# A change to a kernel

A Trainium2 kernel in raw Bass. Each change is traced through the code before it is run; then its result is given, and at the end why.

## The inputs

From the reference program:

~~~python
kernel_name = 'mk_xattn_ffn_d2_seqx_r8_36dc61'
~~~

The reference program's inputs, by name, type and shape:

~~~text
x: float32 [4, 256, 256]
ctx_512: float32 [4, 256, 64]
L0_xattn_Wq: float32 [64, 64]
L0_xattn_Wk: float32 [64, 64]
L0_xattn_gamma_raw: float32 []
L0_ffn_norm1_w: float32 [256]
L0_ffn_norm2_w: float32 [256]
L0_ffn_wq: float32 [256, 2048]
L0_ffn_wk: float32 [256, 512]
L0_ffn_wv: float32 [256, 512]
L0_ffn_wo: float32 [2048, 256]
L0_ffn_gate_w: float32 [256, 8]
L0_ffn_w1: float32 [8, 256, 512]
L0_ffn_w3: float32 [8, 256, 512]
L0_ffn_w2: float32 [8, 512, 256]
L1_ffn_ln1_w: float32 [256]
L1_ffn_wq: float32 [256, 2048]
L1_ffn_wk: float32 [256, 512]
L1_ffn_wv: float32 [256, 512]
L1_ffn_wo: float32 [2048, 256]
L1_ffn_ln2_w: float32 [256]
L1_ffn_gate_w: float32 [256, 8]
L1_ffn_w1: float32 [8, 256, 1024]
L1_ffn_w2: float32 [8, 1024, 256]
L1_ffn_w3: float32 [8, 256, 1024]
~~~

## The kernel

This version passes the check below. Parts that the changes do not touch are left out, as marked.

~~~python
from contextlib import ExitStack
import numpy as np
import concourse.bass as bass
from concourse import mybir
F32 = mybir.dt.float32
I32 = mybir.dt.int32
U32 = mybir.dt.uint32
BF16 = mybir.dt.bfloat16
F32R = mybir.dt.float32r
ALU = mybir.AluOpType
ACT = mybir.ActivationFunctionType
AX_X = mybir.AxisListType.X
P = 128
NB, S, D = 4, 256, 256
# ... lines 15 to 17 left out
TS = S // P
EPS = 1e-5
TOPK_SIM = int(S * 0.3)
ROUNDS = -(-TOPK_SIM // 8)
GH, GD = 4, 16
XKV, XG, XD = 8, 4, 8
# ... lines 24 to 32 left out
XW = D + 1
NXS = (NE + 1) * NB * S // P
QW, KW = 2048, 512
OB = QW // P
WK0, WV0, WO0 = KB * QW, KB * (QW + KW), KB * (QW + 2 * KW)
WA = WO0 + OB * D
# ... lines 39 to 55 stand in the diff
W_N, W_G, W_GAM, W_END = 0, 8, 40, 41
def constants():
    c = np.zeros((P, C_END), np.float32)
    c[:, C_ID:C_ID + P] = np.eye(P)
    c[:, C_TRI:C_TRI + P] = np.triu(np.ones((P, P)), 1)
    c[:, C_ONE:C_ONE + P] = 1.0
# ... lines 62 to 75 left out
    c[:, C_HALF:C_HALF + 2 * NT] = -0.5
# ... lines 77 to 81 left out
    for p, at in enumerate(PIECES):
        sp.dma_start(g["wraw"][:, at:at + PIECE], g["wa_in"][layer][:, at:at + PIECE]).then_inc(g["wa_loaded"][p], 16)
def tile_stats(nc, g, source, tile):
    at = slice(tile, tile + 1) if isinstance(tile, int) else bass.ds(tile, 1)
    return nc.vector.bn_stats(g["stat"][:, at, :].rearrange("p o s -> p (o s)"),
                              g[source][:, at, :].rearrange("p o d -> p (o d)"))
class Norm:
    def __init__(self, nc, g, sem, tag, source, mode, weight=None, banks=()):
        self.nc, self.g, self.source, self.mode, self.weight, self.banks = nc, g, source, mode, weight, banks
        self.steps = sem(f"{tag}_steps")
        self.powed = sem(f"{tag}_powed")
        if mode != "ln":
            self.turned = sem(f"{tag}_turned")
            self.in_yt = sem(f"{tag}_in_yt")
        self.first = NT + {"ln": 1, "rms": 3, "ln+rms": 4}[mode]
        self.scaled = self.first + {"ln": 1, "rms": 0, "ln+rms": 3}[mode]
        self.end = self.scaled + NT
        if mode == "ln+rms":
            self.kept = sem(f"{tag}_kept")
    def rows(self, tile):
        return self.scaled + tile + 1
    def pool(self, pool):
        qd, con, nc = self.g["qd"], self.g["con"], self.nc
        n = 2 if self.mode == "ln+rms" else 1
        pool.wait_ge(self.steps, self.first)
        nc.gpsimd.tensor_tensor(qd[:, 2:2 + n, :], qd[:, 0:n, :],
                                con[:, C_HALF:C_HALF + n * NT].rearrange("p (n t) -> p n t", n=n),
                                ALU.pow).then_inc(self.powed, 1)
    def vector(self, dve):
        nc, g, mode, steps = self.nc, self.g, self.mode, self.steps
        mv, qd, xn, src = (g[k] for k in ("mv", "qd", "xn", self.source))
        mean, var, n = mv[:, :, 0], mv[:, :, 1], NT
        for t in range(NT):
            nc.vector.bn_aggr(mv[:, t, :], g["stat"][:, t, :]).then_inc(steps, 1)
        dve.wait_ge(steps, n)
        if mode == "rms":
            nc.vector.tensor_tensor(qd[:, 6, :], mean, mean, ALU.mult).then_inc(steps, 1)
            dve.wait_ge(steps, n + 1)
            nc.vector.tensor_tensor(qd[:, 7, :], qd[:, 6, :], var, ALU.add).then_inc(steps, 1)
            dve.wait_ge(steps, n + 2)
            nc.vector.tensor_scalar(qd[:, 0, :], qd[:, 7, :], EPS, None, ALU.add).then_inc(steps, 1)
        else:
            nc.vector.tensor_scalar(qd[:, 0, :], var, EPS, None, ALU.add).then_inc(steps, 1)
        if mode == "ln+rms":
            dve.wait_ge(steps, n + 1)
            nc.vector.reciprocal(qd[:, 6, :], qd[:, 0, :]).then_inc(steps, 1)
            dve.wait_ge(steps, n + 2)
            nc.vector.tensor_tensor(qd[:, 7, :], qd[:, 6, :], var, ALU.mult).then_inc(steps, 1)
            dve.wait_ge(steps, n + 3)
            nc.vector.tensor_scalar(qd[:, 1, :], qd[:, 7, :], EPS, None, ALU.add).then_inc(steps, 1)
        dve.wait_ge(self.powed, 1)
        n = self.first
        if mode == "ln":
            nc.vector.scalar_tensor_tensor(out=qd[:, 5, :], in0=mean, scalar=-1.0, in1=qd[:, 2, :],
                                           op0=ALU.mult, op1=ALU.mult).then_inc(steps, 1)
            scale, shift = 2, 5
        elif mode == "ln+rms":
            nc.vector.tensor_tensor(qd[:, 4, :], qd[:, 2, :], qd[:, 3, :], ALU.mult).then_inc(steps, 1)
            nc.vector.scalar_tensor_tensor(out=qd[:, 6, :], in0=mean, scalar=-1.0, in1=qd[:, 2, :],
                                           op0=ALU.mult, op1=ALU.mult).then_inc(steps, 1)
            dve.wait_ge(steps, n + 1)
            nc.vector.scalar_tensor_tensor(out=qd[:, 5, :], in0=mean, scalar=-1.0, in1=qd[:, 4, :],
# ... lines 144 to 148 left out
        for t in range(NT):
            if shift is None:
                nc.vector.tensor_scalar(xn[:, t, :], src[:, t, :], qd[:, scale, t:t + 1], None, ALU.mult).then_inc(steps, 1)
            else:
                nc.vector.tensor_scalar(xn[:, t, :], src[:, t, :], qd[:, scale, t:t + 1], qd[:, shift, t:t + 1],
                                        ALU.mult, ALU.add).then_inc(steps, 1)
    def tensor(self, pe):
        for q in range(NT // 4):
            pe.wait_ge(self.steps, self.rows(4 * q + 3))
            for k in range(KB):
                for j in range(4):
                    mm = self.nc.tensor.transpose(self.g["bank"][self.banks[q * KB + k]][:, j * P:(j + 1) * P],
                                                  self.g["xn"][:, 4 * q + j, k * P:(k + 1) * P],
                                                  self.g["con"][:, C_ID:C_ID + P])
# ... lines 163 to 179 left out
Y_AT = 5
class Ring:
    def __init__(self, lay):
        self.number = {}
        for t in range(-1, NB * lay.units + Y_AT + 3):
# ... lines 185 to 200 stand in the diff
                if at == Y_AT:
                    self.place("Y", c)
                if at == Y_AT + 1:
# ... lines 204 to 209 stand in the diff
    def place(self, *job):
        self.number[job] = len(self.number)
    def bank(self, *job):
        return self.number[job] % 2
    def uses(self, *job):
        return self.number[job] // 2
    def take(self, *job):
        return sorted(self.number[j] for j in self.number if j[0] in "KQ").index(self.number[job])
def high_weights(g, first, n):
    if first >= WO0:
        return g["whi_o"][:, first - WO0:first - WO0 + n]
    return g["whi_qkv"][:, first:first + n]
def split_high(nc, g, act, n, p):
    act.wait_ge(g["wa_loaded"][p], 16 * (n + 1))
    at = slice(PIECES[p], PIECES[p] + PIECE)
    nc.scalar.activation(high_weights(g, PIECES[p], PIECE), g["wraw"][:, at], ACT.Copy).then_inc(g["w_hi"], 1)
def split_low(nc, g, engine, n, p):
    engine.wait_ge(g["w_hi"], n * len(PIECES) + p + 1)
    at = slice(PIECES[p], PIECES[p] + PIECE)
    engine.tensor_tensor(g["wlo"][:, at], g["wraw"][:, at], high_weights(g, PIECES[p], PIECE).bitcast(F32), ALU.subtract).then_inc(g["w_lo"][p], 1)
def front_phase(nc, g, sem, scratch, lay):
    x, y, con, sm, bank, mv, wgt = (g[k] for k in ("x", "y", "con", "sm", "bank", "mv", "wgt"))
    ident = con[:, C_ID:C_ID + P]
    tag, hd, U, KU = f"a{lay.n}", lay.hd, lay.units, lay.kunits
    G = NB * U
    group = lay.heads // lay.kv
    HB = 2 * hd // P
    W = 3 * P
    TERMS = ((0, 0), (0, 1), (1, 0))
    PARTS = [(0, P, C_MASK + P), (P, 2 * P, C_MASK)]
    ring = Ring(lay)
# ... lines 241 to 247 stand in the diff
    v = [scratch(f"{tag}_v{i}", [P, TS, KW]) for i in range(2)]
    qT = [scratch(f"{tag}_qT{i}", [P, HB, S]) for i in range(3)]
    rot = [scratch(f"{tag}_rot{i}", [P, 2, S]) for i in range(2)] if lay.rope else None
    pr = [scratch(f"{tag}_p{i}", [P, 2, W]) for i in range(3)]
    prT = [scratch(f"{tag}_pT{i}", [P, 2, W]) for i in range(2)]
# ... lines 253 to 256 left out
    if lay.n == 0:
# ... lines 258 to 264 left out
        top = scratch("g_top", [P, TS, ROUNDS, 8])
# ... lines 266 to 275 left out
        qk_mm = sem("g_qk_mm")
        qk_sb = sem("g_qk_sb")
        sim_mm = sem("g_sim_mm")
        sim_sb = sem("g_sim_sb")
        sig_sb = sem("g_sig_sb")
# ... lines 281 to 287 stand in the diff
    junk = scratch(f"{tag}_junk", [P, D])
    ms = scratch(f"{tag}_ms", [P, NT])
    ms1 = scratch(f"{tag}_ms1", [P, NT])
    r3 = scratch(f"{tag}_r3", [P, NT])
    logit = scratch(f"{tag}_logit", [P, NT, NE])
# ... lines 293 to 327 left out
    means = sem(f"{tag}_means")
    chain = sem(f"{tag}_chain")
# ... lines 330 to 336 left out
    roped = sem(f"{tag}_roped") if lay.rope else None
# ... lines 338 to 351 left out
    PIECE_Q, PIECE_O = 3, 5
    CH = 10
    def ready(*job):
        if lay.rope:
            return roped, ring.take(*job) + 1
        return q_free[ring.bank(*job)], ring.uses(*job) + 1
    with nc.Block() as block:
        @block.sync
        def _(sp):
            if lay.n == 0:
# ... lines 362 to 365 left out
                sp.dma_start(con[:], g["const_in"]).then_inc(con_in, 16)
# ... lines 367 to 371 left out
            sp.wait_ge(q_full[ring.bank("Q", G - 1)], ring.uses("Q", G - 1) + 1)
# ... lines 373 to 376 left out
        def _(pe):
            def enter(*job):
                if ring.uses(*job):
                    pe.wait_ge(q_free[ring.bank(*job)], ring.uses(*job))
                return psQ[ring.bank(*job)]
# ... lines 382 to 398 left out
            def ranks(b):
                ps = enter("R", b)
                pe.wait_ge(pick2, PICK2 * (b + 1))
                tri, ones = con[:, C_TRI:C_TRI + P], con[:, C_ONE:C_ONE + P]
# ... lines 403 to 419 left out
            def turn_graph(b):
                ps = enter("A", b)
                pe.wait_ge(pick, PICKS * (b + 1))
# ... lines 423 to 426 left out
                mm.then_inc(q_full[ring.bank("A", b)], 1)
            def turn_rows(b):
                ps = enter("X", b)
# ... lines 430 to 433 left out
                mm.then_inc(q_full[ring.bank("X", b)], 1)
            def project(job, b, columns, first):
                ps = enter(*job)
                pe.wait_ge(yb_lo, b + 1)
                pe.wait_ge(q_free[ring.bank("X", b)], ring.uses("X", b) + 1)
                pe.wait_ge(g["w_lo"][0], lay.n + 1)
                if first == 0:
                    for p in range(1, PIECE_Q):
                        pe.wait_ge(g["w_lo"][p], lay.n + 1)
                for i in range(columns // P):
                    for k in range(KB):
                        at = (WK0 + k * KW if job[0] == "K" else k * QW) + first + i * P
# ... lines 446 to 448 left out
                mm.then_inc(q_full[ring.bank(*job)], 1)
            def keys(b, n):
                project(("K", b, n), b, 2 * hd, 2 * n * hd)
            def queries(u):
                project(("Q", u), u // U, 2 * hd, 2 * (u % U) * hd)
            def value_rows(b, t):
                ps = enter("V", b, t)
                for k in range(KB):
                    for wp, xp in TERMS:
                        mm = nc.tensor.matmul(ps[:], yb[b % 2][xp][:, k, t * P:(t + 1) * P],
                                              weights(wp, WV0 + k * KW, KW),
                                              start=(k == 0 and wp + xp == 0), stop=(k == KB - 1 and wp == 1))
                mm.then_inc(q_full[ring.bank("V", b, t)], 1)
            def scores(u):
                pe.wait_ge(*ready("Q", u))
                if u % U % group == 0:
                    pe.wait_ge(*ready("K", u // U, u % U // group))
                for i in range(2):
                    if u >= 1:
                        pe.wait_ge(s_rd, 4 * u - 2 + 2 * i)
                    kv = (2 * (u % U) + i) // group
                    keysT = kT[u // U % 2]
                    for r, (c0, n, _) in enumerate(PARTS):
                        if hd == P:
                            lhs, rhs = qT[u % 3][:, i, r * P:(r + 1) * P], keysT[:, kv, 0:n]
                        else:
                            half = slice(i * hd, (i + 1) * hd)
                            lhs, rhs = qT[u % 3][half, 0, r * P:(r + 1) * P], keysT[half, kv, 0:n]
# ... lines 477 to 486 left out
            def values(u):
                b = u // U
                pe.wait_ge(t_sb, 2 * (u + 1))
                if u % U == 0:
                    for t in range(TS):
                        pe.wait_ge(q_free[ring.bank("V", b, t)], ring.uses("V", b, t) + 1)
                if u >= 1:
                    pe.wait_ge(o_lo, u)
                if hd == P:
                    kv = 2 * (u % U) // group
                    nc.tensor.matmul(psO[:], v[b % 2][:, 0, kv * hd:(kv + 1) * hd], prT[u % 2][:, :, 0:2 * P],
                                     start=True, stop=False)
                    nc.tensor.matmul(psO[:].rearrange("p (i s) -> p i s", i=2)[:, :, P:2 * P], v[b % 2][:, 1, kv * hd:(kv + 1) * hd],
                                     prT[u % 2][:, :, 2 * P:3 * P], start=False, stop=True).then_inc(o_mm, 1)
                    return
                for i in range(2):
                    kv = (2 * (u % U) + i) // group
                    o = psO[i * hd:(i + 1) * hd, 0:S]
                    nc.tensor.matmul(o, v[b % 2][:, 0, kv * hd:(kv + 1) * hd], prT[u % 2][:, i, 0:2 * P], start=True, stop=False)
                    mm = nc.tensor.matmul(o[:, P:2 * P], v[b % 2][:, 1, kv * hd:(kv + 1) * hd], prT[u % 2][:, i, 2 * P:3 * P],
                                          start=False, stop=True)
                mm.then_inc(o_mm, 1)
            def output(u):
                b, at = divmod(u, U)
                pe.wait_ge(o_lo, u + 1)
                if at == 0:
                    if b >= 1:
                        pe.wait_ge(w_rd, b)
                    for p in range(PIECE_Q, PIECE_O):
# ... lines 516 to 521 left out
                                                  weights(wp, WO0 + c * D, D),
                                                  start=(c == 0 and t == 0 and wp + xp == 0),
                                                  stop=(c == OB - 1 and wp == 1), skip_group_check=True)
                mm.then_inc(out_mm, 1)
            if lay.n == 0:
                similarities()
# ... lines 528 to 537 stand in the diff
                if u < G:
# ... lines 539 to 555 stand in the diff
                    if at == Y_AT:
                        turn_output(c)
                    if at == Y_AT + 1:
                        logits(c)
                    if at == Y_AT + 2:
# ... lines 561 to 568 left out
        def _(act):
            def normalize(b):
                act.wait_ge(chain, CH * (b + 1))
                for t in range(TS):
                    if b >= 1:
                        act.wait_ge(q_full[ring.bank("X", b - 1)], ring.uses("X", b - 1) + 1)
                    nc.scalar.activation(xr[:, t, :], x[:, b * TS + t, :], ACT.Identity, scale=coef[:, 6, t:t + 1],
                                         bias=coef[:, 8, t:t + 1]).then_inc(rows, 1)
                for t in range(TS):
                    nc.scalar.activation(y[:, b * TS + t, :], x[:, b * TS + t, :], ACT.Identity, scale=coef[:, 1, t:t + 1],
                                         bias=coef[:, 7, t:t + 1]).then_inc(kept, 1)
            def features(b):
                act.wait_ge(q_full[ring.bank("X", b)], ring.uses("X", b) + 1)
                if b >= 2:
                    act.wait_ge(q_full[ring.bank("Q", (b - 1) * U - 1)], ring.uses("Q", (b - 1) * U - 1) + 1)
                for k in range(KB):
                    w = W_N + 2 * lay.n * KB + k
                    nc.scalar.activation(yb[b % 2][0][:, k, :], psQ[ring.bank("X", b)][:, k * S:(k + 1) * S], ACT.Copy,
                                         scale=sm[:, w:w + 1]).then_inc(yb_hi, 1)
            def value_rows(b, t):
                j = ring.bank("V", b, t)
                act.wait_ge(q_full[j], ring.uses("V", b, t) + 1)
                if b >= 2 and t == 0:
                    act.wait_ge(o_mm, U * (b - 1))
                nc.scalar.activation(v[b % 2][:, t, :], psQ[j][:], ACT.Copy).then_inc(q_free[j], 1)
# ... lines 594 to 657 left out
            if lay.n == 0:
                graph_start()
                for p in range(PIECE_Q):
                    split_high(nc, g, act, 0, p)
                blend(0)
                for p in range(PIECE_Q, PIECE_O):
                    split_high(nc, g, act, 0, p)
            if lay.n == 1:
                for p in range(PIECE_Q):
# ... lines 667 to 690 stand in the diff
                if 3 <= u < G + 3:
                    high_output(u - 3)
                for c in range(NB):
                    at = u - (c + 1) * U
                    if at == Y_AT - 1:
# ... lines 696 to 702 left out
        def dest(job):
            if job[0] == "Q":
                return qT[job[1] % 3][:]
            return kT[job[1] % 2][:, 2 * job[2]:2 * job[2] + 2, :]
        @block.gpsimd
        def _(pool):
            half = con[:, C_HALF:C_HALF + TS]
            def coefficients(b):
                mean, var = mv[:, b * TS:(b + 1) * TS, 0], mv[:, b * TS:(b + 1) * TS, 1]
                c = [coef[:, i, :] for i in range(10)]
                done = b * CH
                pool.wait_ge(means, TS * (b + 1))
                if b >= 1:
                    pool.wait_ge(kept, TS * b)
                    pool.wait_ge(rows, TS * b)
                nc.gpsimd.tensor_scalar(c[0], var, EPS, None, ALU.add).then_inc(chain, 1)
                nc.gpsimd.tensor_scalar(c[9], mean, -1.0, None, ALU.mult).then_inc(chain, 1)
                pool.wait_ge(chain, done + 2)
                nc.gpsimd.tensor_tensor(c[1], c[0], half, ALU.pow).then_inc(chain, 1)
                pool.wait_ge(chain, done + 3)
                nc.gpsimd.tensor_tensor(c[2], c[1], c[1], ALU.mult).then_inc(chain, 1)
                pool.wait_ge(chain, done + 4)
                nc.gpsimd.tensor_tensor(c[3], c[2], var, ALU.mult).then_inc(chain, 1)
                pool.wait_ge(chain, done + 5)
                nc.gpsimd.tensor_scalar(c[4], c[3], EPS, None, ALU.add).then_inc(chain, 1)
                pool.wait_ge(chain, done + 6)
                nc.gpsimd.tensor_tensor(c[5], c[4], half, ALU.pow).then_inc(chain, 1)
                pool.wait_ge(chain, done + 7)
                nc.gpsimd.tensor_tensor(c[6], c[1], c[5], ALU.mult).then_inc(chain, 1)
                pool.wait_ge(chain, done + 8)
                nc.gpsimd.tensor_tensor(c[7], c[9], c[1], ALU.mult).then_inc(chain, 1)
                nc.gpsimd.tensor_tensor(c[8], c[9], c[6], ALU.mult).then_inc(chain, 1)
# ... lines 735 to 740 left out
            def rope(*job):
                if lay.rope:
                    m = ring.take(*job)
                    pool.wait_ge(taken, 2 * (m + 1))
                    pool.wait_ge(q_free[ring.bank(*job)], ring.uses(*job) + 1)
                    nc.gpsimd.tensor_tensor(dest(job), dest(job), rot[m % 2], ALU.add).then_inc(roped, 1)
            def mean_squares(b):
                at = slice(b * TS, (b + 1) * TS)
                pool.wait_ge(squared, TS * (b + 1))
                nc.gpsimd.tensor_scalar(ms1[:, at], ms[:, at], 1.0 / D, EPS, ALU.mult, ALU.add).then_inc(rms, 1)
                pool.wait_ge(rms, 2 * b + 1)
                nc.gpsimd.tensor_tensor(r3[:, at], ms1[:, at], half, ALU.pow).then_inc(rms, 1)
            def send(b):
                if b >= 1:
                    pool.wait_ge(sent, b * 2 * TS * 16)
                for k in range(2):
                    first = C_TOK + k * NT + b * TS
                    nc.gpsimd.tensor_copy(xd[k][:, :, D:XW], con[:, first:first + TS].rearrange("p (t o) -> p t o", o=1)
# ... lines 759 to 770 left out
            if lay.n == 0:
                pool.wait_ge(con_in, 16)
                nc.gpsimd.memset(zero[:, 0:D], 0.0).then_inc(zeroed, 1)
                nc.gpsimd.tensor_copy(zero[:, D:XW], con[:, C_DUM:C_DUM + 1]).then_inc(zeroed, 1)
                pool.wait_ge(stats, 2 * NT + 1)
# ... lines 776 to 787 stand in the diff
                if 1 <= u < G + 1:
# ... lines 789 to 802 stand in the diff
                    if at == Y_AT:
                        mean_squares(c)
                    if at == Y_AT + 2:
                        send(c)
        @block.vector
        def _(dve):
            cos = con[:, C_COS:C_COS + S].rearrange("p (o s) -> p o s", o=1)
            sin = con[:, C_SIN:C_SIN + S].rearrange("p (o s) -> p o s", o=1)
            def row_stats():
# ... lines 812 to 818 left out
                nc.vector.tensor_scalar(gq[:, 0, :], gmv[:, :, 1], EPS, None, ALU.add).then_inc(stats, 1)
            def row_scales():
                dve.wait_ge(gate, 1)
                nc.vector.tensor_scalar(gam[:, 1:2], gam[:, 0:1], -1.0, 1.0, ALU.mult, ALU.add).then_inc(stats, 1)
# ... lines 823 to 829 left out
                nc.vector.tensor_scalar(gq[:, 4, :], gq[:, 2, :], 1.0, None, ALU.add).then_inc(stats, 1)
            def rounds(b, first, end):
                for r in range(first, end):
                    source = sim[:, b, :] if r == 0 else left[b % 2]
                    n = b * PICKS + 2 * TS * r
                    if r == 0:
                        dve.wait_ge(sim_sb, b + 1)
                    for t in range(TS):
                        if n + t >= 2:
                            dve.wait_ge(pick, n + t - 1)
                        nc.vector.max(top[:, t, r, :], source[:, t * S:(t + 1) * S]).then_inc(pick, 1)
                    if r == ROUNDS - 1:
                        return
                    for t in range(TS):
                        dve.wait_ge(pick, n + TS + t - 1)
                        nc.vector.match_replace(left[b % 2][:, t * S:(t + 1) * S], top[:, t, r, :], source[:, t * S:(t + 1) * S],
                                                NEG).then_inc(pick, 1)
            def threshold(b):
                last = (TOPK_SIM - 1) % 8
                n = b * PICKS + 2 * TS * ROUNDS - TS
                dve.wait_ge(sig_sb, b + 1)
                for t in range(TS):
                    dve.wait_ge(pick, n + t - 1)
                    at = slice(t * S, (t + 1) * S)
                    nc.vector.scalar_tensor_tensor(out=left[b % 2][:, at], in0=sim[:, b, at],
                                                   scalar=top[:, t, ROUNDS - 1, last:last + 1], in1=sig[:, b, at],
                                                   op0=ALU.is_ge, op1=ALU.mult).then_inc(pick, 1)
            def mix(b):
                j = ring.bank("A", b)
                dve.wait_ge(q_full[j], ring.uses("A", b) + 1)
                dve.wait_ge(blended, TS * (b + 1))
                xb = x[:, b * TS:(b + 1) * TS, :].rearrange("p t d -> p (t d)")
                nc.vector.scalar_tensor_tensor(out=xg, in0=psQ[j][:], scalar=gam[:, 2:3], in1=xg,
                                               op0=ALU.mult, op1=ALU.add).then_inc(q_free[j], 1)
                dve.wait_ge(q_free[j], ring.uses("A", b) + 1)
                nc.vector.scalar_tensor_tensor(out=xb, in0=left[b % 2], scalar=gam[:, 2:3], in1=xg,
                                               op0=ALU.mult, op1=ALU.add).then_inc(mixed, 1)
                dve.wait_ge(mixed, MIX * b + 1)
                for t in range(TS):
                    tile_stats(nc, g, "x", b * TS + t).then_inc(mixed, 1)
            def graph_rounds(u):
# ... lines 871 to 886 stand in the diff
                    w = W_N + 2 * lay.n * KB + k
                    dve.wait_ge(yb_hi, KB * (b + 1))
                    lo = nc.vector.scalar_tensor_tensor(out=yb[b % 2][1][:, k, :], in0=psQ[j][:, k * S:(k + 1) * S],
                                                        scalar=sm[:, w:w + 1], in1=yb[b % 2][0][:, k, :].bitcast(F32),
                                                        op0=ALU.mult, op1=ALU.subtract)
                    lo.then_inc(q_free[j] if k == KB - 1 else yb_lo, 1)
            def take(*job):
                j = ring.bank(*job)
                dve.wait_ge(q_full[j], ring.uses(*job) + 1)
                if job[0] == "Q" and job[1] >= 3:
                    dve.wait_ge(s_mm, 2 * (job[1] - 2))
                if job[0] == "K" and job[1] >= 2:
                    dve.wait_ge(s_mm, 2 * U * (job[1] - 1))
                if lay.rope:
                    m, h = ring.take(*job), P // 2
                    ps = psQ[j][:].rearrange("p (i s) -> p i s", i=2)
                    if m >= 2:
                        dve.wait_ge(roped, m - 1)
                    nc.vector.tensor_tensor(dest(job), ps, cos.to_broadcast([P, 2, S]), ALU.mult).then_inc(taken, 1)
                    nc.vector.tensor_tensor(rot[m % 2][0:h], ps[h:P], sin[h:P].to_broadcast([h, 2, S]), ALU.mult).then_inc(taken, 1)
                    nc.vector.tensor_tensor(rot[m % 2][h:P], ps[0:h], sin[0:h].to_broadcast([h, 2, S]),
                                            ALU.mult).then_inc(q_free[j], 1)
                elif job[0] == "Q":
                    nc.vector.tensor_copy(qT[job[1] % 3][:, 0, :], psQ[j][:, 0:S]).then_inc(q_free[j], 1)
                else:
                    for i in range(2):
                        for half in range(2):
                            cp = nc.vector.tensor_copy(kT[job[1] % 2][half * hd:(half + 1) * hd, 2 * job[2] + i, :],
                                                       psQ[j][i * hd:(i + 1) * hd, 0:S])
                    cp.then_inc(q_free[j], 1)
            def maxima(u):
                for i in range(2):
# ... lines 919 to 924 left out
                    for r, (c0, n, m) in enumerate(PARTS):
                        k = 2 * i + r
                        nc.vector.tensor_tensor_reduce(pr[u % 3][:, i, c0:c0 + n], psS[i][:, c0:c0 + n],
                                                       con[:, m:m + n], -lay.scale, 3.0e38, ALU.add, ALU.min,
                                                       nmax[u % 3][:, k:k + 1]).then_inc(s_rd, 1)
            def invert(u):
# ... lines 931 to 933 left out
                nc.vector.reciprocal(rinv[u % 3][:], total[u % 3][:]).then_inc(inv, 1)
# ... lines 935 to 937 left out
            def add_output(b):
                dve.wait_ge(kept, TS * (b + 1))
                dve.wait_ge(out_mm, U * (b + 1))
                yt = y[:, b * TS:(b + 1) * TS, :].rearrange("p t d -> p (t d)")
                nc.vector.tensor_tensor(yt, yt, psW[:], ALU.add).then_inc(w_rd, 1)
            def top_two(b):
# ... lines 944 to 956 left out
                iota = con[:, C_IOTA:C_IOTA + NE].rearrange("p (o e) -> p o e", o=1).to_broadcast([P, TS, NE])
# ... lines 958 to 961 left out
                nc.vector.tensor_tensor(both[:, at, :], hot[0][:, at, :], hot[1][:, at, :], ALU.add).then_inc(pick2, 1)
                if b == 0:
                    dve.wait_ge(cleared, 1)
                for i in range(TS):
                    t = b * TS + i
                    dve.wait_ge(pick2, n + 8 + i)
                    nc.vector.tensor_tensor(held[:, t + 1, :], held[:, t, :], both[:, t, :], ALU.add).then_inc(pick2, 1)
            def places(b):
                j, at = ring.bank("R", b), slice(b * TS, (b + 1) * TS)
                dve.wait_ge(q_full[j], ring.uses("R", b) + 1)
                base = con[:, C_EROW:C_EROW + NE].rearrange("p (o e) -> p o e", o=1).to_broadcast([P, TS, NE])
                nc.vector.tensor_tensor(pos, psQ[j][:, 0:TS * NE].rearrange("p (t e) -> p t e", t=TS), base, ALU.add).then_inc(q_free[j], 1)
# ... lines 974 to 977 left out
                nc.vector.tensor_reduce(slotf, mine, AX_X, ALU.add).then_inc(placed, 1)
                dve.wait_ge(placed, 3 * (b + 1))
                nc.vector.tensor_copy(slot[:, b, :], slotf).then_inc(slot_ok, 1)
            def slots():
# ... lines 982 to 987 left out
                thr = con[0:1, C_THR:C_THR + NT].rearrange("p (o k) -> p o k", o=1).to_broadcast([1, NE, NT])
                iota = con[0:1, C_TILE:C_TILE + NSLOT]
# ... lines 990 to 992 left out
                then(nc.vector.tensor_reduce(tiles, fills, AX_X, ALU.add))
                then(nc.vector.tensor_tensor_scan(end, con[0:1, C_ONE:C_ONE + NE], tiles, 0.0, ALU.mult, ALU.add))
# ... lines 995 to 998 left out
                then(nc.vector.tensor_reduce(expert, passed, AX_X, ALU.add))
                then(nc.vector.tensor_reduce(begun, skipped, AX_X, ALU.add))
                then(nc.vector.tensor_tensor(begun, iota, begun, ALU.subtract))
                then(nc.vector.scalar_tensor_tensor(out=tile_row, in0=expert, scalar=float(NB * S // P), in1=begun, op0=ALU.mult, op1=ALU.add))
# ... lines 1003 to 1009 left out
                then(nc.vector.tensor_scalar(gap[:, 2, :], wgt[:, 2, :], 1.0, None, ALU.add))
                then(nc.vector.reciprocal(wgt[:, 0, :], gap[:, 2, :]))
# ... lines 1012 to 1014 left out
            if lay.n == 0:
                row_stats()
                rounds(0, 0, 2)
                row_scales()
                rounds(0, 2, ROUNDS)
                threshold(0)
# ... lines 1021 to 1037 stand in the diff
                    low_output(u - 4)
                if b >= 1 and at == 4:
                    add_output(b - 1)
                if u < G:
                    maxima(u)
                if 1 <= u < G + 1:
# ... lines 1044 to 1059 stand in the diff
                    if at == Y_AT + 1:
                        top_two(c)
                    if at == Y_AT + 2:
                        places(c)
                if lay.n == 0:
                    graph_rounds(u)
            slots()
def key_rows(nc, g, sem, scratch):
    con = g["con"]
# ... lines 1069 to 1090 left out
    def vector(dve, n):
        b = n // 2
        mask = con[:, C_M2:C_M2 + 1] if n % 2 else con[:, C_M1:C_M1 + 1]
        dve.wait_ge(rounded, n + 1)
        nc.vector.scalar_tensor_tensor(out=part[b % 2] if n % 2 else rep[b % 2], in0=part[b % 2], scalar=mask, in1=rep[b % 2],
                                       op0=ALU.mult, op1=ALU.add).then_inc(left, 1)
    return fetch, store, scalar, vector
def expert_phase(nc, g, sem, scratch, lay):
    con, sm, bank, ring, acc, x, y, wgt = (g[k] for k in ("con", "sm", "bank", "ring", "rows", "x", "y", "wgt"))
    tag, NS, C = f"e{lay.n}", lay.steps, lay.chunks
    ident = con[:, C_ID:C_ID + P]
# ... lines 1102 to 1128 left out
    with nc.Block() as block:
        @block.sync
        def _(sp):
            first = [sp.value_load(g["src"][0:1, t:t + 1], min_val=0, max_val=(NXS - 1) * P) for t in range(2)]
            sp.wait_ge(g["sent"][lay.n], NB * 2 * TS * 16)
            for t in range(NSLOT):
                r = first[t] if t < 2 else sp.value_load(g["src"][0:1, t:t + 1], min_val=0, max_val=(NXS - 1) * P)
# ... lines 1136 to 1160 left out
        def _(pool):
            for q in range(NT // 2):
                both = slice(2 * q, 2 * q + 2)
                nc.gpsimd.tensor_tensor(x[:, both, :], x[:, both, :], y[:, both, :], ALU.add).then_inc(summed, 1)
# ... lines 1165 to 1222 left out
        def _(act):
# ... lines 1224 to 1234 left out
            def take(s):
                act.wait_ge(hidt_mm, s + 1)
                if s >= 2:
                    act.wait_ge(dn_mm, s - 1)
                nc.scalar.activation(hidT[s % 2].rearrange("p k t -> p (k t)"), psT[s % 2][:, 0:CF], ACT.Copy).then_inc(hidt_sb, 1)
            take_rows(0)
            take_rows(1)
            for s in range(NS + 1):
# ... lines 1243 to 1246 left out
                if s >= 1:
                    take(s - 1)
# ... lines 1249 to 1251 left out
        def _(dve):
# ... lines 1253 to 1257 left out
            def gather(s):
# ... lines 1259 to 1264 left out
                nc.vector.tensor_tensor(acc[:, t, 0:D], acc[:, t, 0:D], psD[s % 2][:, 0:D], ALU.add).then_inc(added, 1)
            for s in range(NS + 2):
                if s < NS:
                    hide(s)
                if s == NSLOT:
# ... lines 1270 to 1272 left out
                    nc.vector.scalar_tensor_tensor(out=spare, in0=ids, scalar=float(2 * NB * S), in1=con[:, C_TILE:C_TILE + NSLOT],
                                                   op0=ALU.is_ge, op1=ALU.mult).then_inc(home_ok, 1)
                    dve.wait_ge(home_ok, 1)
                    nc.vector.scalar_tensor_tensor(out=home, in0=spare, scalar=float(P), in1=ids,
                                                   op0=ALU.mult, op1=ALU.add).then_inc(home_ok, 1)
# ... lines 1278 to 1282 left out
            for q in range(NT // 2):
                for k in range(2):
                    dve.wait_ge(got[k][q], 16 * (lay.n + 1))
                    for t in (2 * q, 2 * q + 1):
                        if k:
                            dve.wait_ge(mixed, 4 * q + 1 + t % 2)
                        nc.vector.scalar_tensor_tensor(out=x[:, t, :], in0=planes[k][:, t, :], scalar=wgt[:, k, t:t + 1],
                                                       in1=x[:, t, :], op0=ALU.mult, op1=ALU.add).then_inc(mixed, 1)
# ... lines 1291 to 1294 left out
def cross_phase(nc, g, sem, scratch):
    con, bank, x, xn, keys = (g[k] for k in ("con", "bank", "x", "xn", "keys_dram"))
# ... lines 1297 to 1305 left out
    add = [scratch(f"x_add{i}", [P, 8 * TS, XD]) for i in range(2)]
# ... lines 1307 to 1351 left out
    with nc.Block() as block:
        @block.sync
        def _(sp):
            sp.dma_start(tok, g["ctx_tok_in"]).then_inc(loaded, 16)
            def fill(w, tiles, keys):
                sp.dma_start(xslot[:, w], xq[:, tiles, 2 * XG * w:2 * XG * (w + 1), :].rearrange("p t h c -> p t (h c)")
                             ).then_inc(slot_in[w], 16)
                sp.dma_start(kslot[:, 2 * w:2 * w + 2, :], keys).then_inc(slot_in[w], 16)
            sp.wait_ge(blank, 1)
            for b in range(2):
                sp.wait_ge(split, 4 if b == 0 else 4 * NB)
                sp.wait_ge(spread, 2 if b == 0 else 2 * NB)
                if b == 0:
                    for w in range(PAIRS):
                        fill(w, slice(0, TS), keys[0, :, 2 * w:2 * w + 2, :])
                    load_pieces(sp, g, 1)
            with sp.Fori(1, NB) as b:
                for w in range(PAIRS):
                    sp.wait_ge(p_mm, b * (4 * XKV) + 4 * (2 * w + 2 - XKV))
                    fill(w, bass.ds(b * TS, TS), keys[bass.ds(b, 1), :, 2 * w:2 * w + 2, :].rearrange("o p h t -> (o p) h t"))
        @block.gpsimd
        def _(pool):
# ... lines 1374 to 1378 left out
            one = con[:, C_ONE:C_ONE + TS * XG].rearrange("p (t g) -> p t g", t=TS)
# ... lines 1380 to 1398 left out
        def _(dve):
            nc.vector.tensor_copy(ident, con[:, C_ID:C_ID + P]).then_inc(vals_ok, 1)
# ... lines 1401 to 1418 left out
            def step(b, j):
# ... lines 1420 to 1441 left out
                if at and at[1] % 2 == 0:
# ... lines 1443 to 1447 left out
                    nc.vector.reciprocal(r, o[:, :, XD:XV]).then_inc(fin, 1)
                    dve.wait_ge(fin, p * FIN + 1)
                    nc.vector.tensor_tensor(add[w % 2], o[:, :, 0:XD], r.to_broadcast([P, 8 * TS, XD]),
                                            ALU.mult).then_inc(fin, 1)
                    dve.wait_ge(fin, p * FIN + 2)
                    for t in range(TS):
                        tile = slice(c * TS + t, c * TS + t + 1) if isinstance(c, int) else bass.ds(c * TS + t, 1)
                        xt = x[:, tile, 8 * XD * w:8 * XD * (w + 1)].rearrange("p o (k h c) -> p (o h) k c", k=2, h=2)
                        nc.vector.tensor_tensor(xt, xt, add[w % 2][:, 8 * t:8 * t + 8].rearrange("p (h k e) d -> p h k (e d)", h=2, k=2),
                                                ALU.add).then_inc(fin, 1)
# ... lines 1458 to 1502 left out
        def _(pe):
            def step(b, j):
# ... lines 1505 to 1508 left out
                for at, base in ((plain, 0), (shifted, 2 * S)):
# ... lines 1510 to 1512 left out
                    if at is plain and u % 2 == 0:
                        pe.wait_ge(slot_in[u // 2], c * 32 + 32)
                    if at is shifted:
# ... lines 1516 to 1547 left out
                if back and back[1] % 2 == 0:
# ... lines 1549 to 1553 left out
                    for t in range(TS):
                        for h in range(2):
                            mm = nc.tensor.transpose(psU[:, (2 * t + h) * P:(2 * t + h + 1) * P],
                                                     osb[w % 2][:, h * S + t * P:h * S + (t + 1) * P], con[:, C_ID:C_ID + P])
# ... lines 1558 to 1575 left out
def program(nc, x_in, ctx_t, ctx_tok, ctx_rep, wqk, small, const, wa0, wa1, wm0, wm1, out):
    ctx = ExitStack()
    with ctx:
# ... lines 1579 to 1582 left out
        g = {
            "bank": [ctx.enter_context(nc.psum_tensor(f"bank{i}", [P, 512], F32)) for i in range(8)],
            "x": sb("x", [P, NT, D]),
            "y": sb("y", [P, NT, D]),
            "con": sb("con", [P, C_END]),
            "sm": sb("sm", [P, W_END]),
            "stat": sb("stat", [P, NT, 6]),
            "mv": sb("mv", [P, NT, 2]),
# ... lines 1591 to 1601 left out
            "keys_dram": nc.dram_tensor("keys", (NB, P, XKV, S), BF16, kind="Internal").ap(),
# ... lines 1603 to 1625 left out
        def at(name, shape, offset, dt=F32):
# ... lines 1627 to 1632 left out
        for n, lay in enumerate(LAYERS):
# ... lines 1634 to 1690 left out
~~~

## The check

Each version is built for the chip and then run in the instruction-level simulator with its race detector on. The run must end, and the outputs must be finite and agree with the reference within bounds. A version can fail by a data race, a semaphore race, a deadlock, NaN or inf, wrong values, a read of memory that it has not written, or a refusal by the build. The simulator fills memory that was never written with NaN and refuses most reads of bytes that still belong to an earlier tile. The race detector takes semaphore waits and drains, with what follows from them, as order. Queue order serves between TensorE's matmuls and transposes, except in the row-tile case below; on another engine it does not order a compute instruction's write after an earlier compute instruction's read, whatever the distance. It also counts as data races, when nothing orders them, two engines on one PSUM bank and 32-partition quadrant, reads included; two matmuls from different row tiles of one tiling mode into one bank and quadrant; and two Pool instructions in which different Q7 cores both read or both write the same 16 partitions, the cores being counted from each operand's start partition. A wait on an engine's compute instruction covers its earlier compute instructions. Most reads of SBUF or PSUM bytes last written under another tensor's name are refused, padding included.

## Change 1, to the kernel above

~~~diff
--- before.py
+++ after.py
@@ -39,17 +39,20 @@
 PIECE = KB * 2 * KW
 PIECES = (WK0, 0, PIECE, WO0, WO0 + PIECE)
 class Layer:
-    def __init__(self, n, heads, kv, f, rope, act, a_at, m_at, x_at, k_at, v_at):
+    def __init__(self, n, heads, kv, f, rope, act, a_at, m_at, x_at, k0, k_at, v_at):
         self.n, self.heads, self.kv, self.rope, self.act = n, heads, kv, rope, act
-        self.a_at, self.m_at, self.x_at, self.k_at, self.v_at = a_at, m_at, x_at, k_at, v_at
+        self.first = {"A": (-1,), "M": (-1,), "X": (-1,), "K": k0, "V": (0, 1)}
+        self.later = {"A": (a_at,), "M": (m_at,), "X": (x_at,), "K": k_at, "V": v_at}
         self.hd = QW // heads
         self.units = heads // 2
         self.kunits = kv // 2
         self.scale = float(1.0 / np.sqrt(self.hd))
         self.chunks = f // CF
         self.steps = self.chunks * NSLOT
-LAYERS = [Layer(0, 16, 4, 512, True, ACT.Silu, 3, 3, 5, (6, 9), (7, 8)),
-          Layer(1, 32, 8, 1024, False, ACT.Relu, None, 3, 5, (7, 8, 9, 10), (11, 12))]
+    def due(self, job, c, n=0):
+        return self.first[job][n] if c == 0 else (c - 1) * self.units + self.later[job][n]
+LAYERS = [Layer(0, 16, 4, 512, True, ACT.Silu, 3, 3, 5, (-1, 2), (6, 9), (7, 8)),
+          Layer(1, 32, 8, 1024, False, ACT.Relu, None, 3, 5, (-1, 2, 3, 4), (7, 8, 9, 10), (11, 12))]
 C_ID, C_TRI, C_ONE, C_MASK, C_COS, C_SIN = 0, 128, 256, 384, 640, 896
 C_GM, C_IOTA, C_THR, C_TILE, C_HALF, C_M1, C_M2, C_EROW, C_TOK, C_DUM, C_END = (
     1152, 1156, 1164, 1172, 1196, 1212, 1213, 1214, 1222, 1238, 1239)
@@ -185,16 +188,15 @@
             if 0 <= t and t + 2 < NB * lay.units:
                 self.place("Q", t + 2)
             for c in range(NB):
-                at = t - (c - 1) * lay.units
-                if lay.a_at is not None and (t == -1 if c == 0 else at == lay.a_at):
+                if lay.n == 0 and t == lay.due("A", c):
                     self.place("A", c)
-                if t == -1 if c == 0 else at == lay.x_at:
+                if t == lay.due("X", c):
                     self.place("X", c)
                 for n in range(lay.kunits):
-                    if t == -1 if c == 0 else at == lay.k_at[n]:
+                    if t == lay.due("K", c, n):
                         self.place("K", c, n)
                 for n in range(TS):
-                    if t == -1 if c == 0 else at == lay.v_at[n]:
+                    if t == lay.due("V", c, n):
                         self.place("V", c, n)
             for c in range(NB):
                 at = t - (c + 1) * lay.units
@@ -204,6 +206,9 @@
                     self.place("L", c)
                 if at == Y_AT + 2:
                     self.place("R", c)
+            if t == -1:
+                self.place("Q", 0)
+                self.place("Q", 1)
             if t == -1:
                 self.place("Q", 0)
                 self.place("Q", 1)
@@ -241,7 +246,7 @@
     def weights(part, first, n):
         return high_weights(g, first, n) if part == 0 else g["wlo"][:, first:first + n]
     xr = scratch(f"{tag}_xr", [P, TS, D])
-    coef = scratch(f"{tag}_coef", [P, 10, TS])
+    coef = scratch(f"{tag}_coef", [P, 12, TS])
     yb = [[scratch(f"{tag}_yb{i}_{h}", [P, KB, S], F32R) for h in range(2)] for i in range(2)]
     oT = [[scratch(f"{tag}_oT{i}_{h}", [P, HB * S], F32R) for h in range(2)] for i in range(3)]
     kT = [scratch(f"{tag}_kT{i}", [P, lay.kv, S]) for i in range(2)]
@@ -281,7 +286,7 @@
         pick = sem("g_pick")
         blended = sem("g_blended")
         mixed = sem("g_mixed")
-    PICKS, EARLY = 2 * TS * ROUNDS, 6
+    PICKS, EARLY = 2 * TS * ROUNDS, 5
     MIX = 1 + TS
     xd = [scratch(f"{tag}_xd{k}", [P, TS, XW]) for k in range(2)]
     yTr = scratch(f"{tag}_yTr", [P, KB, S])
@@ -528,10 +533,7 @@
                 turn_graph(0)
                 pe.wait_ge(sig_sb, NB)
             turn_rows(0)
-            for n in range(KU):
-                keys(0, n)
-            for t in range(TS):
-                value_rows(0, t)
+            keys(0, 0)
             queries(0)
             queries(1)
             for u in range(G + Y_AT + 3):
@@ -539,17 +541,16 @@
                     scores(u)
                 if u + 2 < G:
                     queries(u + 2)
-                for c in range(1, NB):
-                    at = u - (c - 1) * U
-                    if at == lay.a_at:
+                for c in range(NB):
+                    if lay.n == 0 and u == lay.due("A", c):
                         turn_graph(c)
-                    if at == lay.x_at:
+                    if u == lay.due("X", c):
                         turn_rows(c)
                     for n in range(KU):
-                        if at == lay.k_at[n]:
+                        if u == lay.due("K", c, n):
                             keys(c, n)
                     for t in range(TS):
-                        if at == lay.v_at[t]:
+                        if u == lay.due("V", c, t):
                             value_rows(c, t)
                 for c in range(NB):
                     at = u - (c + 1) * U
@@ -667,24 +668,21 @@
                     split_high(nc, g, act, 1, p)
             normalize(0)
             features(0)
-            for t in range(TS):
-                value_rows(0, t)
             if lay.n == 1:
                 for p in range(PIECE_Q, PIECE_O):
                     split_high(nc, g, act, 1, p)
             for u in range(G + Y_AT + 2):
                 if u < G:
                     exponents(u)
-                for c in range(1, NB):
-                    at = u - (c - 1) * U
-                    if lay.n == 0 and at == lay.a_at - 1:
+                for c in range(NB):
+                    if lay.n == 0 and c and u == lay.due("A", c) - 1:
                         blend(c)
-                    if at == lay.x_at - 1:
+                    if c and u == lay.due("X", c) - 1:
                         normalize(c)
-                    if at == lay.x_at:
+                    if u == lay.due("X", c):
                         features(c)
                     for t in range(TS):
-                        if at == lay.v_at[t]:
+                        if u == lay.due("V", c, t):
                             value_rows(c, t)
                 if 2 <= u < G + 2:
                     turned(u - 2)
@@ -776,12 +774,10 @@
                 nc.gpsimd.tensor_tensor(gq[:, 1, :], gq[:, 0, :], con[:, C_HALF:C_HALF + NT], ALU.pow).then_inc(rstd, 1)
                 for p in range(PIECE_Q):
                     split_low(nc, g, nc.gpsimd, 0, p)
-            coefficients(0)
-            if lay.n == 1:
-                for p in range(1, PIECE_O):
-                    split_low(nc, g, nc.gpsimd, 1, p)
-            for n in range(KU):
-                rope("K", 0, n)
+            pool.wait_ge(chain, 4)
+            nc.gpsimd.tensor_tensor(coef[:, 10:12, :], coef[:, 0:5:4, :],
+                                    con[:, C_HALF:C_HALF + 2 * TS].rearrange("p (n t) -> p n t", n=2), ALU.pow).then_inc(chain, 1)
+            rope("K", 0, 0)
             rope("Q", 0)
             rope("Q", 1)
             for u in range(G + Y_AT + 3):
@@ -789,14 +785,13 @@
                     divide(u - 1)
                 if u + 2 < G:
                     rope("Q", u + 2)
-                if lay.n == 0 and u in (1, 2):
-                    split_low(nc, g, nc.gpsimd, 0, PIECE_Q + u - 1)
-                for c in range(1, NB):
-                    at = u - (c - 1) * U
-                    if at == lay.m_at:
+                if u in (1, 2):
+                    split_low(nc, g, nc.gpsimd, lay.n, PIECE_Q + u - 1)
+                for c in range(NB):
+                    if c and u == lay.due("M", c):
                         coefficients(c)
                     for n in range(KU):
-                        if at == lay.k_at[n]:
+                        if u == lay.due("K", c, n):
                             rope("K", c, n)
                 for c in range(NB):
                     at = u - (c + 1) * U
@@ -871,16 +866,35 @@
                 for c in range(1, NB):
                     at = u - (c - 1) * U
                     if c == 1 and at in (0, 1):
-                        rounds(1, EARLY + 2 * at, EARLY + 2 * (at + 1))
+                        rounds(1, EARLY + 2 * at, EARLY + 2 * (at + 1) + at)
                     if c > 1 and -6 <= at < 2:
                         rounds(c, (at + 6) * ROUNDS // 8, (at + 7) * ROUNDS // 8)
-                    if at == lay.a_at - 1:
+                    if u == lay.due("A", c) - 1:
                         threshold(c)
             def moments(b):
                 if lay.n == 0:
                     dve.wait_ge(mixed, MIX * (b + 1))
                 for t in range(TS):
                     nc.vector.bn_aggr(mv[:, b * TS + t, :], g["stat"][:, b * TS + t, :]).then_inc(means, 1)
+            def first_coefficients():
+                mean, var = mv[:, 0:TS, 0], mv[:, 0:TS, 1]
+                c = [coef[:, i, :] for i in range(12)]
+                dve.wait_ge(means, TS)
+                nc.vector.tensor_scalar(c[0], var, EPS, None, ALU.add).then_inc(chain, 1)
+                dve.wait_ge(chain, 1)
+                nc.vector.reciprocal(c[2], c[0]).then_inc(chain, 1)
+                dve.wait_ge(chain, 2)
+                nc.vector.tensor_tensor(c[3], c[2], var, ALU.mult).then_inc(chain, 1)
+                dve.wait_ge(chain, 3)
+                nc.vector.tensor_scalar(c[4], c[3], EPS, None, ALU.add).then_inc(chain, 1)
+                dve.wait_ge(chain, 5)
+                nc.vector.tensor_tensor(c[6], c[10], c[11], ALU.mult).then_inc(chain, 1)
+                nc.vector.tensor_copy(c[1], c[10]).then_inc(chain, 1)
+                nc.vector.scalar_tensor_tensor(out=c[7], in0=mean, scalar=-1.0, in1=c[10], op0=ALU.mult, op1=ALU.mult).then_inc(chain, 1)
+                dve.wait_ge(chain, 6)
+                nc.vector.scalar_tensor_tensor(out=c[8], in0=mean, scalar=-1.0, in1=c[6], op0=ALU.mult, op1=ALU.mult).then_inc(chain, 1)
+                dve.wait_ge(chain, 9)
+                nc.vector.memset(c[9], 0.0).then_inc(chain, 1)
             def features(b):
                 j = ring.bank("X", b)
                 for k in range(KB):
@@ -1021,17 +1035,18 @@
                 rounds(1, 0, 1)
                 mix(0)
             moments(0)
+            first_coefficients()
             if lay.n == 0:
-                rounds(1, 1, 4)
+                rounds(1, 1, 3)
             if lay.n == 1:
-                split_low(nc, g, nc.vector, 1, 0)
+                for p in range(PIECE_Q):
+                    split_low(nc, g, nc.vector, 1, p)
             features(0)
-            for n in range(KU):
-                take("K", 0, n)
+            take("K", 0, 0)
             take("Q", 0)
             take("Q", 1)
             if lay.n == 0:
-                rounds(1, 4, EARLY)
+                rounds(1, 3, EARLY)
             for u in range(G + Y_AT + 3):
                 b, at = divmod(u, U)
                 if 4 <= u < G + 4:
@@ -1044,16 +1059,15 @@
                     invert(u - 1)
                 if u + 2 < G:
                     take("Q", u + 2)
-                for c in range(1, NB):
-                    at = u - (c - 1) * U
-                    if at == lay.a_at:
+                for c in range(NB):
+                    if lay.n == 0 and u == lay.due("A", c):
                         mix(c)
-                    if at == lay.m_at:
+                    if u == lay.due("M", c):
                         moments(c)
-                    if at == lay.x_at:
+                    if u == lay.due("X", c):
                         features(c)
                     for n in range(KU):
-                        if at == lay.k_at[n]:
+                        if u == lay.due("K", c, n):
                             take("K", c, n)
                 for c in range(NB):
                     at = u - (c + 1) * U
~~~

### Trace

1. The hunks in order.
   - `Layer`: adds `first`, `later` and `due`; batch 0 gets K slots (-1, 2) or (-1, 2, 3, 4) and V slots (0, 1).
   - `Ring` placements now follow `due`.
   - `Ring`, later hunk: adds an `if t == -1:` block placing `Q 0` and `Q 1`, ahead of an identical one.
   - `coef` grows from 10 to 12 rows; `EARLY` goes from 6 to 5.
   - TensorE: only `keys(0, 0)` stays before the loop, and the loop covers c = 0.
   - ScalarE: the early `value_rows(0, t)` moves into the loop.
   - Pool: `coefficients(0)` becomes one `pow` into rows 10:12, with one early K rope; the layer 1 low splits move.
   - VectorE: `graph_rounds` limits change, `first_coefficients` is new, and the early `rounds` and `take` calls change.

2. Schedule helper. Layer 0 has 16 heads, so U = 8, and 4 kv heads give KU = 2. `due("K", 0, 0)` is -1, `due("K", 0, 1)` is 2, V is 0 and 1. For c = 1, `due("A", 1)` = 0 + 3 = 3, as before; for c = 3, `due("X", 3)` = 2 * 8 + 5 = 21, also as before. `due("M", 0)` is -1 and u never reaches it. Layer 1's `a_at` of None gives trouble only if `due("A", c)` is evaluated for c > 0: Ring, TensorE and VectorE guard with `lay.n == 0`, and so does the ScalarE `blend` line. That closes.

3. Coefficients chain for batch 0. VectorE makes c[0], c[2], c[3], c[4] with increments 1 to 4, each behind a wait for the former. Pool waits `chain` 4, reads `coef[:, 0:5:4, :]`, which is rows 0 and 4 with shape [128, 2, 2], and writes rows 10 and 11 in the same shape; `C_HALF` holds 16 columns, and 4 are used. Its increment makes 5. VectorE waits 5, then issues c[6], c[1], c[7] for 8.
   Does `wait_ge(chain, 6)` cover c[6]? It is the first of the three in VectorE's strict FIFO, and Pool adds nothing more, so 6 implies c[6] is complete. c[8] gives 9 and the memset gives 10 = CH, which `normalize(0)` awaits. Pool's `coefficients(1)` starts at done = 10. All operands lie in SBUF and each row is written before its read. Closed.

4. Top-k rounds. ROUNDS = ceil(76 / 8) = 10. Batch 1 runs 0; 1 and 2; 3 and 4; then at u = 0 `rounds(1, 5, 7)`; at u = 1 `rounds(1, 7, 10)`. The total is 10, each round once, in order. `threshold(1)` comes at u = 2, when due A is 3. The pick counts follow the round numbers, so this closes.

5. Ring numbering, layer 0. `place` is `self.number[job] = len(self.number)`. At t = -1: A0 = 0, X0 = 1, K(0,0) = 2. K(0,1), V(0,0) and V(0,1) are due later. No Y, L or R is placed, since `at` is -1 - 8(c + 1). The new block then gives Q0 = 3, Q1 = 4.
   The old block follows. What does a second placement do to existing keys? The dictionary holds five keys, so `Q0` becomes 5; its key already exists and the length stays 5, so `Q1` also becomes 5. At t = 0 `self.place("Q", 2)` again sees length 5 and takes 5. V(0,0) is then 6, and so on. Numbers 3 and 4 belong to no job, and three jobs share 5.

6. The consequence on the semaphores. Bank is number % 2 and uses is number // 2. Q0, Q1 and Q2 all have bank 1, uses 2. Before them, bank 1 has just X0 (uses 0), and bank 0 has A0 (uses 0) and K(0,0) (uses 1).

7. TensorE at the start of layer 0. `turn_graph(0)` enters bank 0 without a wait, `turn_rows(0)` enters bank 1 without a wait. `keys(0, 0)` waits `q_free[0]` >= 1, which `mix(0)` supplies, and also `q_free[1]` >= 1 through `ring.uses("X", b) + 1`, which the last low half of `features(0)` supplies. Then `queries(0)` calls `enter("Q", 0)`:
   `pe.wait_ge(q_free[ring.bank(*job)], ring.uses(*job))`, that is `q_free[1]` >= 2.

8. Can anything bring `q_free[1]` to 2? Printed increments on bank 1 are those of jobs numbered odd: X0's gives 1. The next job on bank 1 is Q0 itself. Its release comes from `take("Q", 0)` on VectorE, whose third instruction under rope increments it, but only after `dve.wait_ge(q_full[j], ring.uses(*job) + 1)`, that is `q_full[1]` >= 3. `q_full[1]` stands at 1 from `turn_rows(0)`, and its next increment needs the query projection TensorE is holding. TensorE and VectorE wait on each other.

9. Could another engine free it? ScalarE frees banks through `value_rows`, and V(0,0) is number 6, bank 0, reached only inside the loop after `exponents(0)`; TensorE would have to produce those rows first, in program order after Q0. Pool's `rope("Q", 0)` waits on `taken` from VectorE and increments `roped` only. Some semaphore setup lines are left out, but a release tied to numbers 3 or 4 has no job to come from. The count cannot rise.

10. Is anything sooner? K(0,0) is full at `q_full[0]` = 2, and `take("K", 0, 0)` waits for 2; `ring.take` gives index 0, and Pool's rope waits `taken` 2 and `q_free[0]` 2, both met. `weights` for K are behind `w_lo[0..2]`. No unordered access appears on this path. The layer 1 moves (`split_low` pieces 0 to 2 on VectorE, 3 and 4 on Pool at u = 1, 2) cover all five pieces, but lie beyond the stop.

11. Weighing. The duplicated placement leaves two ring slots with no job, so the first query projection waits for a second release of bank 1 that only its own consumer could later give. This does not depend on timing. The shared number of Q0, Q1 and Q2 would muddle later waits, but no such job is ever entered. The forecast is a hang in layer 0's front phase, before any output is written.

Verdict before the run: it deadlocks (chance of passing: 2 in 100).

### Result

The version deadlocked.

~~~text
DeadlockException: Deadlock detected!
simulate(): machine quiescent with 29 timeline(s) still parked — deadlock:
  core 0 I-127: parked on SemWait { wait: SyncWait { sync_type: semaphore, id: 184, ant_name: Some("a0_q_free1"), wait_mode: sem_ge_imm, wait_value: Some(2), wait_reg: None }, receive_overhead_ns: 12 }
  core 0 I-2045: parked on SemWait { wait: SyncWait { sync_type: semaphore, id: 188, ant_name: Some("a0_s_rd"), wait_mode: sem_ge_imm, wait_value: Some(1), wait_reg: None }, receive_overhead_ns: 8 }
  core 0 I-2721: parked on SemWait { wait: SyncWait { sync_type: semaphore, id: 185, ant_name: Some("a0_taken"), wait_mode: sem_ge_imm, wait_value: Some(4), wait_reg: None }, receive_overhead_ns: 8 }
  core 0 I-3265: parked on SemWait { wait: SyncWait { sync_type: semaphore, id: 182, ant_name: Some("a0_q_full1"), wait_mode: sem_ge_imm, wait_value: Some(3), wait_reg: None }, receive_overhead_ns: 7 }
[cut]
~~~

## Trying a fix

Steps 5 to 8 found this fault: the second `Q` placement in `Ring`. I-127, parked on `a0_q_free1` for 2, is step 7's `queries(0)`; I-3265, on `a0_q_full1` for 3, is step 8's `take("Q", 0)`. The repair drops the duplicate block; the message is cut.

~~~diff
--- before.py
+++ after.py
@@ -207,7 +207,4 @@
                 if at == Y_AT + 2:
                     self.place("R", c)
-            if t == -1:
-                self.place("Q", 0)
-                self.place("Q", 1)
             if t == -1:
                 self.place("Q", 0)
~~~

Layer 0 now numbers A0, X0, K(0,0), Q0, Q1, Q2, V(0,0) as 0 to 6, the order in which TensorE enters them, so Q0 waits for one release of bank 1, which X0 gives. Layer 1 numbers likewise. The risk is a fault the hang hid: the later V and K slots, the split `chain` or the moved low splits. Their printed counts and orders agree, so a pass is likely. Chance of passing: 86 in 100.

The patched version passed the check.

The pass confirms that the duplicate placement was the whole of the hang, and that nothing it hid fails the check; the patched version was not run on a chip. The patch cures the fault and gives up no part of the change's new schedule. No other repeated placement stands in the printed lines. The run covers the rest of the change together, so no single hunk is proven alone.

## Why change 1 failed

The rule comes from the code: `place` numbers a job by the count of distinct keys, so each job has to be placed exactly once, or the wait counts taken from the numbers no longer match the jobs that use each bank; here one of them cannot be met. Before the change one `if t == -1:` block placed `Q 0` and `Q 1`, after the other jobs of that step, and every number had its job. A chip would hang too, as the Trainium skill's page on debugging hangs lists unsatisfiable semaphore waits as a cause.

The trace in hindsight. Step 5 decided it by running `place` on keys that already exist; steps 6 to 8 turned that into waits that nothing can meet. The pass of the patched version leaves the new coefficients chain, the moved V and K jobs and the split top-k rounds without a failure in the simulator, as steps 2 to 4 had it. Step 9 admitted that semaphore setup lines were left out; the parked wait on `q_free[1]` settles that nothing there brings the count to 2. Step 11 mentions the shared number of Q0, Q1 and Q2, which is the same fault and absent from the patched version.

To carry over. Where a change alters a table that numbers jobs by `len(self.number)`, run the placements by hand and check that each job is placed exactly once; a repeated key leaves numbers with no job, and the waits derived from the shifted numbers may never be met.
